# A change to a kernel

A Trainium2 kernel in raw Bass. Each change is traced through the code before it is run; then its result is given, and at the end why.

## The inputs

From the reference program:

~~~python
kernel_name = 'mk_early_fusion_d2_tok_img1024_r4_685913'
~~~

The reference program's inputs, by name, type and shape:

~~~text
x: float32 [16, 3, 96, 96]
txt: float32 [16, 128, 256]
L0_tok_cls_token: float32 [1, 1, 256]
L0_tok_cls_pos_embedding: float32 [1, 1, 256]
L0_tok_ln1_g: float32 [768]
L0_tok_ln1_b: float32 [768]
L0_tok_W: float32 [768, 256]
L0_tok_bias: float32 [256]
L0_tok_ln2_g: float32 [256]
L0_tok_ln2_b: float32 [256]
L0_attn_W_in: float32 [256, 560]
L0_attn_b_in: float32 [560]
L0_attn_A_log: float32 [16]
L0_attn_W_out: float32 [256, 256]
L0_attn_b_out: float32 [256]
L0_ffn_macro_w: float32 [256, 4]
L0_ffn_micro_w: float32 [4, 256, 2]
L0_ffn_gate_w: float32 [8, 256, 512]
L0_ffn_up_w: float32 [8, 256, 512]
L0_ffn_down_w: float32 [8, 512, 256]
L1_attn_Wq: float32 [256, 256]
L1_attn_bq: float32 [256]
L1_attn_Wk: float32 [256, 256]
L1_attn_bk: float32 [256]
L1_attn_Wv: float32 [256, 256]
L1_attn_bv: float32 [256]
L1_attn_Wf: float32 [256, 256]
L1_attn_bf: float32 [256]
L1_ffn_w1: float32 [4, 256, 1024]
L1_ffn_b1: float32 [4, 1024]
L1_ffn_w2: float32 [4, 1024, 256]
L1_ffn_b2: float32 [4, 256]
L1_ffn_wr: float32 [256, 4]
L1_ffn_br: float32 [4]
~~~

## The kernel

This version passes the check below. Parts that the changes do not touch are left out, as marked.

~~~python
from contextlib import ExitStack
import numpy as np
import concourse.bass as bass
from concourse import mybir
F32 = mybir.dt.float32
BF16 = mybir.dt.bfloat16
F16 = mybir.dt.float16
I32 = mybir.dt.int32
U32 = mybir.dt.uint32
ALU = mybir.AluOpType
ACT = mybir.ActivationFunctionType
AX = mybir.AxisListType.X
AXS = [mybir.AxisListType.X, mybir.AxisListType.XY]
P = 128
BATCH, TEXT, D = 16, 128, 256
GRID, PATCH, CH = 6, 16, 3
IMG = GRID * GRID + 1
SEQ = IMG + TEXT
PDIM = PATCH * PATCH * CH
PC = PDIM // P
KC = D // P
PER = 3
IT = -(-BATCH // PER)
IROWS = PER * IMG
IPAD = 112
LAST = BATCH - PER * (IT - 1)
NT = BATCH + IT
PB = IT * PER
NS = 16
SG = 3
SB = PB // SG
# ... lines 32 to 35 left out
E1, F1, TOPK = 4, 1024, 2
# ... lines 37 to 42 left out
HF = F1 // F0
W1N = KC * F1 + (F1 // P) * D
# ... lines 45 to 53 stand in the diff
PIECES = (2, 3)
NFULL = -(-BATCH * SEQ // P)
NCST = 3 * P + NT + 4 * NT + 4 * NFULL + SLOT1 + NT + TOPK * NT + 3
NCOL = 22
NWS = KC * (96 + D + D + 12)
XW0 = G0 * E0 * W0N
CW = 1024
# ... lines 61 to 67 left out
NR = G0 + G0 * E0
AHEAD = 2
SAT = 17.0
SIDE = KC * SEQ
# ... lines 72 to 76 left out
    def take(self, shape, dt=F32):
        n = int(np.prod(shape))
        words = n if dt not in (BF16, F16) else ceil_even(n) // 2
        assert self.at + words <= self.words, (self.at, words, self.words)
        ap = self.t[:, self.at:self.at + words]
        self.at += ceil_even(words)
        if dt != F32:
            ap = ap.bitcast(dt)
        if len(shape) == 1:
            return ap
        names = "abcdef"[:len(shape)]
        kw = {c: s for c, s in zip(names[1:], shape[1:])}
        return ap.rearrange(f"p ({' '.join(names)}) -> p {' '.join(names)}", **kw)
class Chain:
    def __init__(self, eng, sem):
        self.eng, self.sem, self.n, self.loop = eng, sem, 0, None
    def link(self, ins):
        ins.then_inc(self.sem, 1)
        if self.loop is None:
            self.n += 1
            self.eng.wait_ge(self.sem, self.n)
        else:
            self.loop[1] += 1
            self.eng.wait_ge(self.sem, self.loop[0] * self.loop[2] + (self.n + self.loop[1]))
    def begin(self, i, per):
        self.loop = [i, 0, per]
    def end(self, trips):
# ... lines 104 to 110 stand in the diff
    pairs = (n - 3 - apart) // 2
    body(0, 0, 0)
# ... lines 113 to 118 left out
def known(i, value):
    return isinstance(i, int) and i == value
def batch_cols(view, t, rows):
# ... lines 122 to 124 left out
    part = view[:, :, bass.ds((t - BATCH) * (PER * SEQ), PER * SEQ)]
# ... lines 126 to 130 left out
def build(nc, txt, patches, wtok, cols, rows_a, consts, pe_table, wsmall, w0, wattn, rows_f, w1, wsmall1,
          b2rows, out):
    with ExitStack() as ctx:
        def sb(name, shape, dt=F32):
            return ctx.enter_context(nc.sbuf_tensor(name, shape, dt))
        def sem(name):
            return ctx.enter_context(nc.semaphore(name))
        h = sb("h", [P, NT, D])
        XW, YW = G0 * E0 * W0N, 16800
        X = sb("X", [P, XW])
        Y = sb("Y", [P, YW])
# ... lines 142 to 147 left out
        onesf = sb("onesf", [P, P])
# ... lines 149 to 176 left out
        PS = ctx.enter_context(nc.psum_tensor("PS", [P, 8, 512], F32))
# ... lines 178 to 183 left out
        k_ident = cst[:, 0:P]
# ... lines 185 to 196 left out
        c_bz, c_bq, c_bk = ccols[:, 12:14], ccols[:, 14:16], ccols[:, 16:18]
# ... lines 198 to 239 left out
        assert rd.at <= NT * PAY1
        ra1 = Region(Y, YW)
# ... lines 242 to 248 stand in the diff
        w1l = ra1.take([W1W], F16)
        xnt = X[:, XW - BATCH * D:XW].rearrange("p (t n) -> p t n", t=BATCH)
        XNT_LOAD = ((XW - BATCH * D) // CW - 2) // 2
        rl = Region(wsm, NWS)
        rowsF = rl.take([2, D])
        small1 = rl.take([NSM1])
        wr1 = small1[:, 0:4 * KC].rearrange("p (k e) -> p k e", k=KC)
        c_b1c = small1[:, 4 * KC:4 * KC + (F1 // P) * E1]
# ... lines 257 to 263 stand in the diff
        b2all = end.take([E1, D])
        rest1 = end.take([E1, D])
        rx = Region(X, XE)
        xnF = rx.take([IT + 2, D])
        xTi = rx.take([KC, PB * IMG])
        xTb = rx.take([2, KC, SEQ])
        qkT = rx.take([2, 2, KC, SEQ])
# ... lines 271 to 282 stand in the diff
        early = Region(X, XE, rg.at)
        inrow1, intile1 = early.take([TOPK * NT, P], BF16), early.take([TOPK * NT, 3, SLOT1], BF16)
# ... lines 285 to 287 left out
        x1in = rg.take([2, 2, PAY1])
        y1buf = rg.take([2, 2, D])
        x1h, x1l = rg.take([2, KC, T1], F16), rg.take([2, KC, T1], F16)
# ... lines 291 to 297 stand in the diff
            return w0x[:, 2 * n * CW:(2 * n + 1) * CW]
        def w0_low(n):
            return w0x[:, (2 * n + 1) * CW:2 * (n + 1) * CW]
# ... lines 301 to 324 left out
        w0_loaded = [sem(f"w0_loaded{i}") for i in range(XW // CW // 2)]
# ... lines 326 to 350 left out
        stage_free = sem("stage_free")
        w_high = sem("w_high")
        stats_ready = sem("stats_ready")
# ... lines 354 to 388 left out
        prep_copied = sem("prep_copied")
        prep_psum = sem("prep_psum")
# ... lines 391 to 394 left out
        attn_loaded = sem("attn_loaded")
# ... lines 396 to 398 left out
        q_psum = sem("q_psum")
        k_psum = sem("k_psum")
        v_psum = sem("v_psum")
        rope_mul = sem("rope_mul")
        rope_done = sem("rope_done")
        v_copied = sem("v_copied")
        s_psum = sem("s_psum")
        s_max = sem("s_max")
        max_negated = sem("max_negated")
        p_exp = sem("p_exp")
# ... lines 409 to 416 stand in the diff
        small1_loaded = sem("small1_loaded")
# ... lines 418 to 420 left out
        gb_split = sem("gb_split")
        c_psum = sem("c_psum")
# ... lines 423 to 448 left out
        def store_image(engine, i):
# ... lines 450 to 452 left out
            engine.dma_start(pieces(out[i:BATCH:PER, 0:IMG, :]), pieces(image)).then_inc(out_written, 16)
        def store_out(sp):
# ... lines 455 to 457 left out
            sp.wait_ge(out_written, 16 * (1 + PER))
        def pe_count(pe, done):
            pe.wait_ge(choice_ready, done + 1)
# ... lines 461 to 464 left out
        def row_pieces(done):
            first, last = ACT_ROWS[done], (1 + done) * NT
            step = -(-(last - first) // PIECES[done])
            return [(c, min(c + step, last)) for c in range(first, last, step)]
        def act_rows(act, done, inrow):
            act.wait_ge(rows_known, done + 1)
# ... lines 471 to 526 left out
        def positions(dve, chain, choices, tiles, done, inrow, intile, unit):
# ... lines 528 to 605 left out
            from_, to = (tok[:, i, 0:tiles] for i in (1, 2))
# ... lines 607 to 646 left out
        def pe_experts0(pe):
# ... lines 648 to 652 left out
            def products_in(i, s, w_, slot):
                if s == 0:
                    pe.wait_ge(x_lo, i + 1)
                for u in range(2):
                    n = 0
                    for k in range(KC):
                        off = in_w0(s * W0N + (u * KC + k) * F0)
# ... lines 660 to 807 left out
        def pe_experts1(pe, meanwhile):
# ... lines 809 to 815 left out
            def products_in(i, s, w_, slot):
# ... lines 817 to 821 left out
                for c in range(4):
                    n = 0
                    for k in range(KC):
                        off = (s * KC + k) * F0 + c * P
# ... lines 826 to 830 left out
            def product_out(i, s, w_):
# ... lines 832 to 834 left out
                for a in range(tiles_of(i)):
                    for c in range(4):
                        off = KC * F1 + (4 * s + c) * D
# ... lines 838 to 846 left out
            def tile(i, slot, j):
                w_ = weights(i)
# ... lines 849 to 852 left out
                if not known(i, 0):
                    last = held[1] if slot == 1 or isinstance(i, int) and held[0] == i - 1 else weights(i - 1)
# ... lines 855 to 864 left out
            w_ = weights(n)
# ... lines 866 to 875 left out
        def act_experts1(act):
            def split_x(i, slot):
                act.wait_ge(x1_tr, i + 1)
                to, from_ = x_parts(i, x1h, slot)
# ... lines 880 to 962 left out
        def pool_slots1(pool):
            pool.wait_ge(rows_stored, 96)
            pool.wait_ge(source_ready, 2)
            def gather(n):
# ... lines 967 to 970 left out
                nc.gpsimd.indirect_dma_start(
                    out=x1in[:, u % 2, n - first_tile(u), :], out_offset=None, in_=xs1,
                    in_offset=bass.IndirectOffsetOnAxis(ap=source[:, n:n + 1], axis=0)).then_inc(x1_in[u % 2], 16)
# ... lines 974 to 987 left out
        def sp_rest(sp):
# ... lines 989 to 1000 left out
            sp.dma_start(wqk, wattn[:, 0:2 * KC * D]).then_inc(attn_loaded, 16)
            for i, w_ in enumerate((wvx, wfx)):
# ... lines 1003 to 1009 stand in the diff
                sp.wait_ge(y_out[k], 16 * ((SLOT0 + 1 - k) // 2))
            for k, parts in enumerate(BACK):
                for t, n, step in parts:
                    tiles = slice(t, t + (n - 1) * step + 1, step)
# ... lines 1014 to 1017 left out
        def act_rest(act, roots, normal):
# ... lines 1019 to 1028 left out
            act.wait_ge(w0_split, XW // CW)
# ... lines 1030 to 1033 left out
        def pe_rest(pe):
            pe_count(pe, 0)
            pe_slots(pe, 0, NT, SLOT0, inrow0, intile0)
            pe.wait_ge(w0_split, XW // CW)
# ... lines 1038 to 1046 left out
        def dve_rest(dve, chain, scales, inverse_roots):
            raw, tmp = rc[:, :, :], rb[:, :, :]
            dve.wait_ge(stats_ready, NT)
# ... lines 1050 to 1086 left out
        def sp_attention(sp):
            sp.wait_ge(h_loaded[2], 16 * len(BACK[2]))
            sp.dma_start(b2all.rearrange("p a n -> p (a n)"), b2rows.broadcast_to([P, E1 * D])).then_inc(b2_loaded, 16)
            with sp.Fori(0, W1W // CW // 2) as n:
                for k in range(2):
                    sp.wait_ge(stage_free, 2 * n + (k + 1))
                    sp.dma_start(stage[:, k, :], w1[:, bass.ds((2 * n + k) * CW, CW)]).then_inc(stage_full[k], 16)
# ... lines 1094 to 1107 stand in the diff
                for k in range(KC):
                    ins = nc.tensor.transpose(PS[:, IMAGE_BANK[n], k * P:(k + 1) * P], xnF[:, 2 + n, k * P:(k + 1) * P],
                                              k_ident)
# ... lines 1111 to 1117 left out
            def text(b, slot):
# ... lines 1119 to 1121 left out
                for k in range(KC):
                    ins = nc.tensor.transpose(PS[:, 7, k * P:(k + 1) * P], xnF[:, slot, k * P:(k + 1) * P], k_ident)
# ... lines 1124 to 1144 stand in the diff
                pe.wait_ge(rope_done, 2 * b + 2)
                for o_, q0, q1, k1 in ((0, IMG, SEQ, SEQ), (SEQ, 0, IMG, IMG)):
# ... lines 1147 to 1150 left out
            def transpose_p(b, slot):
                pe.wait_ge(p_normed, b + 1)
                if known(b, 0):
                    pe.wait_ge(xTi_copied, 2)
                nc.tensor.transpose(PS[:, 4, 0:P], pA[:, IMG:SEQ], k_ident)
# ... lines 1156 to 1209 stand in the diff
            project(0, 0)
            image(1)
            text(1, 1)
# ... lines 1213 to 1235 stand in the diff
            def image(n):
                act.wait_ge(xi_tr, n + 1)
                nc.scalar.activation(xTi[:, :, n * IROWS:(n + 1) * IROWS],
                                     PS[:, IMAGE_BANK[n], 0:KC * P].rearrange("p (k r) -> p k r", k=KC)[:, :, 0:IROWS],
                                     ACT.Copy).then_inc(xTi_copied, 1)
            def beside(n):
                nc.scalar.activation(xTi[:, :, n * IROWS:(n + 1) * IROWS],
                                     PS[:, 7, BESIDE:BESIDE + KC * P].rearrange("p (k r) -> p k r", k=KC)[:, :, 0:IROWS],
                                     ACT.Copy).then_inc(xTi_copied, 1)
            def text(b, slot):
                act.wait_ge(xn_tr, AHEAD + NF + b + 1)
                if isinstance(b, int) and 4 <= b < IT + 2:
                    beside(b - 2)
                nc.scalar.activation(xTb[:, slot, :, IMG:SEQ], PS[:, 7, 0:KC * P].rearrange("p (k r) -> p k r", k=KC),
                                     ACT.Copy).then_inc(xTb_copied, 1)
            def exps(b):
                act.wait_ge(s_max, b + 1)
                nc.scalar.activation(nmax, smax, ACT.Copy, scale=-SCALE).then_inc(max_negated, 1)
                act.wait_ge(max_negated, b + 1)
                nc.scalar.activation(pA, sA1, ACT.Exp, bias=nmax[:, 0:1], scale=SCALE, accum_out=psum_[:, 0:1])
                nc.scalar.activation(pB[0:IMG, :], sB1[0:IMG, :], ACT.Exp, bias=nmax[0:IMG, 1:2], scale=SCALE,
# ... lines 1257 to 1292 stand in the diff
        def pool_attention(pool):
            pool.wait_ge(attn_loaded, 96)
            def image(b):
                if b % PER == 0:
                    pool.wait_ge(xTi_copied, b // PER + 1)
                if b >= 2:
                    pool.wait_ge(k_psum, b - 1)
                    pool.wait_ge(v_psum, b - 1)
                nc.gpsimd.tensor_copy(xTb[:, b % 2, :, 0:IMG], xTi[:, :, b * IMG:(b + 1) * IMG]).then_inc(xTb_image, 1)
            def rope(b):
                for i in range(2):
                    pool.wait_ge(rope_mul, 2 * b + i + 1)
                    nc.gpsimd.tensor_tensor(qkT[:, b % 2, i], tcos[:, i], tsin[:, i], ALU.add).then_inc(rope_done, 1)
            def bias(b):
                pool.wait_ge(xn_ready, NF + b + 1)
                nc.gpsimd.tensor_tensor(h[:, b, :], h[:, b, :], rowsF[:, 1, :], ALU.add).then_inc(bf_added, 1)
            def low(n):
                k = n % 2
                pool.wait_ge(w_high, len(BY_ACT) + n + 1)
                nc.gpsimd.tensor_tensor(w1l[:, n * CW:(n + 1) * CW], stage[:, k, :], w1h[:, n * CW:(n + 1) * CW],
                                        ALU.subtract).then_inc(stage_free, 1)
            def image_bias(n):
                pool.wait_ge(xi_ready, n + 1)
                nc.gpsimd.tensor_tensor(h[:, BATCH + n, :], h[:, BATCH + n, :], rowsF[:, 1, :], ALU.add)\
                    .then_inc(bi_added, 1)
# ... lines 1318 to 1323 stand in the diff
                if b < BATCH - 1:
                    rope(b + 1)
# ... lines 1326 to 1333 stand in the diff
                for i in tiles:
                    nc.vector.bn_stats(stats[:, i, 0, :], h[:, i, :]).then_inc(back_stats, 1)
            def moments_back(t, n, tiles, counted, meanwhile=None):
# ... lines 1337 to 1341 left out
            def norm(b, t, slot):
                dve.wait_ge(xn_tr, NF + b + 1)
                nc.vector.tensor_scalar(xnF[:, slot:slot + 1, :], h[:, bass.ds(t, 1), :], mv[:, bass.ds(t, 1), 0],
                                        rstd[:, bass.ds(t, 1)], ALU.subtract, ALU.mult).then_inc(xn_ready, 1)
            def norm_image(n):
# ... lines 1347 to 1368 stand in the diff
                chain.link(nc.vector.tensor_tensor_reduce(sA1, PS[:, 3, 0:SEQ], k_mask, 1.0, -3e38, ALU.add, ALU.max, smax[:, 0:1]))
                nc.vector.tensor_reduce(smax[0:IMG, 1:2], sB1[0:IMG, :], AX, ALU.max).then_inc(s_max, 1)
            def normalise_p(b, slot):
                dve.wait_ge(p_exp, b + 1)
                chain.link(nc.vector.reciprocal(rsum[:, slot, :], psum_))
# ... lines 1374 to 1380 stand in the diff
                if b in IMAGE_BASE:
                    t = BATCH + IMAGE_BASE.index(b)
                    nc.vector.tensor_scalar(raw1[0:IROWS, :, t:t + 1], PS[0:IROWS, 6, PAY1:PAY1 + E1].unsqueeze(2),
# ... lines 1384 to 1394 stand in the diff
            dve.wait_ge(attn_loaded, 96)
            chain.link(nc.vector.memset(k_mask[:, 0:IMG], 0.0))
# ... lines 1397 to 1405 left out
            moments_back(1, BATCH + 1, (1, 2, 3, BATCH + 1), 6)
            norm_image(1)
# ... lines 1408 to 1436 stand in the diff
                    e, half = divmod(TOPS_IN.index(b), 2)
# ... lines 1438 to 1444 stand in the diff
                chain.link(nc.vector.tensor_tensor(old, over(mv[:, :, 0], E1), over_experts(sums1[:, 0:E1]), ALU.mult))
                chain.link(nc.vector.tensor_tensor(old, old, over_experts(sums1[:, E1:2 * E1]), ALU.add))
                chain.link(nc.vector.tensor_tensor(raw1, raw1, old, ALU.add))
# ... lines 1448 to 1484 stand in the diff
            for t, n in ((0, 8), (8, 8), (BATCH, IT)):
# ... lines 1486 to 1489 left out
        def act_layer1(act, roots, normal):
# ... lines 1491 to 1500 left out
            act.wait_ge(stage_free, AHEAD + W1W // CW)
            act_rows(act, 1, inrow1)
            act.wait_ge(c_psum, 2)
# ... lines 1504 to 1508 left out
            for i in range(1, PER):
# ... lines 1510 to 1526 stand in the diff
                    for n, (g_, w_) in enumerate(((gbh, w1h), (gbh, w1l), (gbl, w1h))):
                        left = g_[:, e * (F1 // P) + c:e * (F1 // P) + c + 1].broadcast_to([P, P])
                        ins = nc.tensor.matmul(PS[:, 6, 0:D], left, w_[:, off:off + D], start=(first and c == 0 and n == 0),
                                               stop=(last and c == F1 // P - 1 and n == 2))
                return ins
            def biases_rest():
# ... lines 1533 to 1544 stand in the diff
            biases_rest()
# ... lines 1546 to 1551 left out
            def meanwhile():
                biases_sum(3, False, True).then_inc(c_psum, 1)
            pe_experts1(pe, meanwhile)
        def pool_layer1(pool):
# ... lines 1556 to 1562 stand in the diff
            def off_mean():
                chain.link(nc.vector.tensor_tensor(l2, over(mv[:, :, 0], E1), over_experts(sums1[:, 0:E1]), ALU.mult))
# ... lines 1565 to 1574 left out
            dve.wait_ge(w_high, len(BY_ACT) + W1W // CW)
# ... lines 1576 to 1594 left out
        def _(sp):
# ... lines 1596 to 1603 left out
            sp.dma_start(rows.rearrange("p a n -> p (a n)"), rows_a.broadcast_to([P, 6 * D])).then_inc(rows_loaded, 16)
# ... lines 1605 to 1609 left out
            for m in range(XW // CW // 2):
# ... lines 1611 to 1613 left out
                to = X[:, at + 2 * CW:at + 4 * CW] if m < XW // CW // 2 - 1 else stage.rearrange("p a n -> p (a n)")
                sp.dma_start(to, w0[:, at:at + 2 * CW]).then_inc(w0_loaded[m], 16)
# ... lines 1616 to 1670 left out
        def _(act):
# ... lines 1672 to 1715 left out
            def copy_text(i):
                act.wait_ge(text_tr, i + 1)
                src = PS[:, i % 4, :].rearrange("p (b k r) -> p k b r", b=2, k=KC)
                to = xT[:, :, 2 * i * SEQ:2 * (i + 1) * SEQ].rearrange("p k (b s) -> p k b s", s=SEQ)[:, :, :, IMG:SEQ]
                nc.scalar.activation(to, src, ACT.Copy).then_inc(text_copied, 1)
            def move_text(n):
                g, b = n // 2, PER * (n % 2)
                act.wait_ge(bcd_psum, n + 1)
                for to, q in ((sD, 2), (sC, 1)):
                    part = to[32 * g:32 * g + 32, b * SEQ:(b + PER) * SEQ].rearrange("p (b s) -> p b s", s=SEQ)[:, :, IMG:SEQ]
# ... lines 1726 to 2226 left out
~~~

## The check

Each version is built for the chip and then run in the instruction-level simulator with its race detector on. The run must end, and the outputs must be finite and agree with the reference within bounds. A version can fail by a data race, a semaphore race, a deadlock, NaN or inf, wrong values, a read of memory that it has not written, or a refusal by the build. The simulator fills memory that was never written with NaN and refuses most reads of bytes that still belong to an earlier tile. The race detector takes semaphore waits and drains, with what follows from them, as order. Queue order serves between TensorE's matmuls and transposes, except in the row-tile case below; on another engine it does not order a compute instruction's write after an earlier compute instruction's read, whatever the distance. It also counts as data races, when nothing orders them, two engines on one PSUM bank and 32-partition quadrant, reads included; two matmuls from different row tiles of one tiling mode into one bank and quadrant; and two Pool instructions in which different Q7 cores both read or both write the same 16 partitions, the cores being counted from each operand's start partition. A wait on an engine's compute instruction covers its earlier compute instructions. Most reads of SBUF or PSUM bytes last written under another tensor's name are refused, padding included.

## Change 1, to the kernel above

~~~diff
--- before.py
+++ after.py
@@ -45,9 +45,10 @@
 W1W = E1 * W1N
 PAY0 = D + E0
 PAY1 = D + E1
+PAYV = PAY1 + E1
+HALF = PAY1 // 2
 TOKENS = NT * P
 BACK = (((0, 2, BATCH),), ((1, 3, 1), (BATCH + 1, 1, 1)), ((4, BATCH - 4, 1), (BATCH + 2, IT - 2, 1)))
-IMAGE_BIAS = 8
 BESIDE = 2 * P
 PADS, PETAB = 4, 5
 ACT_ROWS = (6, 12)
@@ -104,7 +105,7 @@
         assert self.loop[1] == self.loop[2], self.loop
         self.n += trips * self.loop[2]
         self.loop = None
-C_BANKS = (0, 5)
+C_BANKS = (0, 1)
 def tile_rows(t):
     return P if t < BATCH else IROWS if t < NT - 1 else LAST * IMG
 def pipelined(eng, n, body, apart=0):
@@ -242,7 +243,7 @@
         pay1 = ra1.take([NT, PAY1])
         wqk = ra1.take([2 * KC * D])
         wq, wk = (wqk[:, i * KC * D:(i + 1) * KC * D].rearrange("p (k n) -> p k n", k=KC) for i in range(2))
-        wvx, wfx = ra1.take([KC, PAY1]), ra1.take([KC, PAY1])
+        wvx, wfx = ra1.take([KC, PAYV]), ra1.take([KC, PAY1])
         tab = ra1.take([NATT - 4 * KC * D])
         k_cos, k_sin, k_nsin = (tab[:, i * SEQ:(i + 1) * SEQ] for i in range(3))
         k_causal, k_mask = tab[:, 3 * SEQ:3 * SEQ + P], tab[:, 3 * SEQ + P:4 * SEQ + P]
@@ -257,7 +258,7 @@
         c_br = small1[:, NSM1 - E1:NSM1]
         gb1 = rl.take([(F1 // P) * E1])
         gbh, gbl = rl.take([(F1 // P) * E1], F16), rl.take([(F1 // P) * E1], F16)
-        sums1, bfT = rl.take([2 * E1]), rl.take([KC])
+        sums1, bT = rl.take([2 * E1]), rl.take([2, KC])
         XE = XW - W1W // 2 - 2 * E1 * D
         end = Region(X, XW, XE)
         w1h = end.take([W1W], F16)
@@ -271,12 +272,11 @@
         qT, kT = qkT[:, :, 0], qkT[:, :, 1]
         tcos = rx.take([2, KC, SEQ])
         tsin = rx.take([2, KC, SEQ])
-        vb = rx.take([2, 2, D])
+        vb = rx.take([2, 2, PAY1])
         sA1, sB1 = rx.take([SEQ]), rx.take([IMG])
         pA, pB = rx.take([SEQ]), rx.take([IMG])
-        pT1, pT2 = rx.take([P]), rx.take([SEQ])
-        oTb = rx.take([KC, P])
-        oTi = rx.take([KC, PB * IMG])
+        pT1, pT2 = rx.take([P]), rx.take([P])
+        pTi = rx.take([PER, IROWS])
         nmax, smax, psum_ = (rx.take([2]) for _ in range(3))
         rsum = rx.take([2, 2])
         rg = Region(X, XE)
@@ -291,7 +291,7 @@
         h1Th, h1Tl = rg.take([2, 4, T1], F16), rg.take([2, 4, T1], F16)
         assert early.at <= rg.at
         csum = rg.take([D])
-        wfT = tcos.rearrange("p i k s -> p (i k s)")[:, 0:KC * D].rearrange("p (k n) -> p k n", k=KC)
+        wfT, wvT = (v.rearrange("p i k s -> p (i k s)")[:, 0:KC * D].rearrange("p (k n) -> p k n", k=KC) for v in (tcos, tsin))
         base1, part1, raw1 = rc[:, 0:4, :], rc[:, 4:8, :], rc[:, 8:12, :]
         w0x = X[:, :].bitcast(F16)
         def w0_high(n):
@@ -409,8 +409,6 @@
         p_normed = sem("p_normed")
         pt_psum = sem("pt_psum")
         pt_copied = sem("pt_copied")
-        ot_psum = sem("ot_psum")
-        ot_copied = sem("ot_copied")
         pr_psum = sem("pr_psum")
         bf_added = sem("bf_added")
         h3_added = sem("h3_added")
@@ -1003,7 +1001,7 @@
                 from_ = wattn[:, (2 + i) * KC * D:(3 + i) * KC * D]
                 sp.dma_start(w_[:, :, 0:D], from_.rearrange("p (k n) -> p k n", k=KC)).then_inc(attn_loaded, 16)
             sp.dma_start(tab, wattn[:, 4 * KC * D:NATT]).then_inc(attn_loaded, 16)
-            sp.dma_start(wvx[:, :, D:PAY1], wsmall1[:, 0:KC * E1].rearrange("p (k e) -> p k e", k=KC)).then_inc(attn_loaded, 16)
+            sp.dma_start(wvx[:, :, PAY1:PAYV], wsmall1[:, 0:KC * E1].rearrange("p (k e) -> p k e", k=KC)).then_inc(attn_loaded, 16)
             sp.dma_start(rowsF.rearrange("p a n -> p (a n)"), rows_f.broadcast_to([P, 2 * D])).then_inc(attn_loaded, 16)
             sp.dma_start(small1, wsmall1).then_inc(small1_loaded, 16)
             for k in range(2):
@@ -1094,14 +1092,22 @@
         def heads(eng, body):
             for b in range(BATCH):
                 body(b, b % 2)
+        def bias_out(pe, e):
+            n = 0
+            for c in range(F1 // P):
+                off = e * W1N + KC * F1 + c * D
+                for g_, w_ in ((gbh, w1h), (gbh, w1l), (gbl, w1h)):
+                    left = g_[:, e * (F1 // P) + c:e * (F1 // P) + c + 1].broadcast_to([P, P])
+                    ins = nc.tensor.matmul(PS[:, C_BANKS[e // 2], (e % 2) * D:(e % 2 + 1) * D], left,
+                                           w_[:, off:off + D], start=(n == 0), stop=(n == 3 * (F1 // P) - 1))
+                    n += 1
+            if e % 2:
+                ins.then_inc(c_psum, 1)
         IMAGE_BANK = (6, 4)
-        OUT_BANK = (0, 1, 2, 7, 3, 4)
         IMAGE_BASE = range(4, 4 + IT)
         TOPS_IN = (4, 5, 6, 7, 10, 11, 14)
-        PR_TEXT = [b + 1 for b in range(BATCH - 2)] + [BATCH + 2, BATCH + 4]
-        PR_IMAGE = (BATCH - 1, BATCH, BATCH + 1, BATCH + 3, BATCH + 5, BATCH + 6)
-        H3_TEXT = [b + 1 for b in range(BATCH - 2)] + [BATCH + 1, BATCH + 4]
-        H3_IMAGE = (BATCH - 1, BATCH, BATCH + 2, BATCH + 3, BATCH + 5, BATCH + 6)
+        ADDED_TEXT = [b + 1 + b // PER for b in range(BATCH)]
+        ADDED_IMAGE = [(PER + 1) * (n + 1) for n in range(IT - 1)] + [NT]
         def pe_attention(pe):
             def image(n):
                 pe.wait_ge(xi_ready, n + 1)
@@ -1124,21 +1130,23 @@
                 if isinstance(b, int) and 4 <= b < IT + 2:
                     ins = beside(b - 2)
                 ins.then_inc(xn_tr, 1)
-            def project(b, slot):
+            def project(b, slot, between=None):
                 pe.wait_ge(xTb_copied, b + 1)
                 pe.wait_ge(xTb_image, b + 1)
                 wait_from(pe, v_copied, b)
                 for bank, w_, done in ((0, wq, q_psum), (1, wk, k_psum)):
                     for k in range(KC):
-                        nc.tensor.matmul(PS[0:IMG, bank, SIDE:SIDE + P], xTb[:, slot, k, 0:IMG],
-                                         wvx[:, k, bank * P:(bank + 1) * P], start=(k == 0), stop=(k == KC - 1))
+                        nc.tensor.matmul(PS[0:IMG, bank, SIDE:SIDE + HALF], xTb[:, slot, k, 0:IMG],
+                                         wvx[:, k, bank * HALF:(bank + 1) * HALF], start=(k == 0), stop=(k == KC - 1))
                     for m in range(KC):
                         for k in range(KC):
                             ins = nc.tensor.matmul(PS[:, bank, m * SEQ:(m + 1) * SEQ], w_[:, k, m * P:(m + 1) * P],
                                                    xTb[:, slot, k, :], start=(k == 0), stop=(k == KC - 1))
                     ins.then_inc(done, 1)
+                if between:
+                    between()
                 for k in range(KC):
-                    ins = nc.tensor.matmul(PS[:, 2, 0:PAY1], xTb[:, slot, k, IMG:SEQ], wvx[:, k, :],
+                    ins = nc.tensor.matmul(PS[:, 2, 0:PAYV], xTb[:, slot, k, IMG:SEQ], wvx[:, k, :],
                                            start=(k == 0), stop=(k == KC - 1))
                 ins.then_inc(v_psum, 1)
             def scores(b, slot):
@@ -1156,54 +1164,63 @@
                 nc.tensor.transpose(PS[0:IMG, 4, P + IMG:P + SEQ], pA[:, 0:IMG], k_ident)
                 nc.tensor.transpose(PS[0:IMG, 4, P:P + IMG], pB[0:IMG, :], k_ident[0:IMG, 0:IMG]).then_inc(pt_psum, 1)
             def values(b, slot):
-                if known(b, 0):
-                    pe.wait_ge(prep_copied, 3)
+                if b == 0:
+                    pe.wait_ge(prep_copied, 4)
                 pe.wait_ge(pt_copied, b + 1)
                 pe.wait_ge(v_copied, b + 1)
-                for m in range(KC):
-                    nc.tensor.matmul(PS[:, 5, m * SEQ:(m + 1) * SEQ], vb[0:IMG, slot, 1, m * P:(m + 1) * P], pT2[0:IMG, :],
-                                     start=True, stop=False)
-                    ins = nc.tensor.matmul(PS[:, 5, m * SEQ + IMG:(m + 1) * SEQ], vb[:, slot, 0, m * P:(m + 1) * P], pT1,
-                                           start=False, stop=True)
-                ins.then_inc(ot_psum, 1)
-            def out_text(b, slot):
-                pe.wait_ge(ot_copied, 2 * b + 2)
                 if b:
-                    pe.wait_ge(h3_added, H3_TEXT[b - 1])
-                for m in range(KC):
-                    ins = nc.tensor.matmul(PS[:, 6, 0:PAY1], oTb[:, m, :], wfx[:, m, :], start=(m == 0), stop=(m == KC - 1))
+                    pe.wait_ge(h3_added, ADDED_TEXT[b - 1])
+                nc.tensor.matmul(PS[:, 6, 0:PAY1], pT2[0:IMG, :], vb[0:IMG, slot, 1, :], start=True, stop=False)
+                ins = nc.tensor.matmul(PS[:, 6, 0:PAY1], pT1, vb[:, slot, 0, :], start=False, stop=True)
                 if b in IMAGE_BASE:
                     n = IMAGE_BASE.index(b)
                     pe.wait_ge(xTi_copied, n + 1)
                     for k in range(KC):
-                        ins = nc.tensor.matmul(PS[0:IROWS, 6, PAY1:PAY1 + E1], xTi[:, k, n * IROWS:(n + 1) * IROWS], wr1[:, k, :],
+                        ins = nc.tensor.matmul(PS[0:IROWS, 6, PAY1:PAYV], xTi[:, k, n * IROWS:(n + 1) * IROWS], wr1[:, k, :],
                                                start=(k == 0), stop=(k == KC - 1))
                 ins.then_inc(pr_psum, 1)
-            def out_image(n):
-                r = tile_rows(BATCH + n)
-                for m in range(KC):
-                    ins = nc.tensor.matmul(PS[0:r, OUT_BANK[n], 0:PAY1], oTi[:, m, n * IROWS:n * IROWS + r], wfx[:, m, :],
-                                           start=(m == 0), stop=(m == KC - 1))
-                ins.then_inc(pr_psum, 1)
+                n, part = b // PER, b % PER
+                if part == 0 and n:
+                    pe.wait_ge(h3_added, ADDED_IMAGE[n - 1])
+                last = part == PER - 1 or b == BATCH - 1
+                ins = nc.tensor.matmul(PS[0:IROWS, 5, 0:PAY1], pTi[0:IMG, part, :], vb[0:IMG, slot, 1, :],
+                                       start=(part == 0), stop=last)
+                if last:
+                    ins.then_inc(pr_psum, 1)
             def prepare_logits():
                 pe.wait_ge(attn_loaded, 96)
                 pe.wait_ge(small1_loaded, 16)
-                for c in range(KC):
-                    for m in range(KC):
-                        nc.tensor.transpose(PS[:, 3, (c * KC + m) * P:(c * KC + m + 1) * P], wfx[:, m, c * P:(c + 1) * P],
-                                            k_ident)
-                for c in range(KC):
-                    ins = nc.tensor.matmul(PS[:, 5, c:c + 1], rowsF[0:1, 1, c * P:(c + 1) * P], onesf[0:1, 0:1],
-                                           start=True, stop=True)
+                for bank, w_ in ((3, wfx), (2, wvx)):
+                    for c in range(KC):
+                        for m in range(KC):
+                            nc.tensor.transpose(PS[:, bank, (c * KC + m) * P:(c * KC + m + 1) * P], w_[:, m, c * P:(c + 1) * P],
+                                                k_ident)
+                for i in range(2):
+                    for c in range(KC):
+                        ins = nc.tensor.matmul(PS[:, 5, i * KC + c:i * KC + c + 1], rowsF[0:1, i, c * P:(c + 1) * P],
+                                               onesf[0:1, 0:1], start=True, stop=True)
                 ins.then_inc(prep_psum, 1)
                 pe.wait_ge(prep_copied, 2)
-                lefts = [lambda c: wfT[:, c, 0:P], lambda c: wfT[:, c, P:D], lambda c: onesf[:, :],
-                         lambda c: bfT[:, c:c + 1].broadcast_to([P, P])]
+                lefts = [lambda c: wfT[:, c, 0:P], lambda c: wfT[:, c, P:D], lambda c: onesf[:, :]]
                 for n, left in enumerate(lefts):
                     for c in range(KC):
                         ins = nc.tensor.matmul(PS[:, 5, 8 + n * E1:8 + (n + 1) * E1], left(c), wr1[:, c, :],
                                                start=(c == 0), stop=(c == KC - 1))
                 ins.then_inc(prep_psum, 1)
+                pe.wait_ge(prep_copied, 3)
+                for k in range(KC):
+                    for m in range(KC):
+                        nc.tensor.matmul(PS[:, k, 0:PAY1], wvT[:, m, k * P:(k + 1) * P], wfx[:, m, :],
+                                         start=(m == 0), stop=(m == KC - 1))
+                for m in range(KC):
+                    nc.tensor.matmul(PS[:, 2, 0:PAY1], bT[:, 0, m:m + 1].broadcast_to([P, P]), wfx[:, m, :],
+                                     start=(m == 0), stop=False)
+                nc.tensor.matmul(PS[:, 2, 0:D], onesf[0:1, :], rowsF[0:1, 1, :], start=False, stop=False)
+                for c in range(KC):
+                    ins = nc.tensor.matmul(PS[:, 2, D:PAY1], bT[:, 1, c:c + 1].broadcast_to([P, P]), wr1[:, c, :],
+                                           start=False, stop=(c == KC - 1))
+                ins.then_inc(prep_psum, 1)
+                pe.wait_ge(prep_copied, 4)
             prepare_logits()
             image(0)
             text(0, 0)
@@ -1213,23 +1230,17 @@
             def batch(b, slot):
                 scores(b, slot)
                 if b < BATCH - 1:
-                    project(b + 1, 1 - slot)
+                    project(b + 1, 1 - slot, lambda: transpose_p(b, slot))
                 else:
                     pe.wait_ge(v_copied, BATCH)
-                    for n in range(3):
-                        out_image(n)
-                transpose_p(b, slot)
-                if not known(b, 0):
-                    out_text(b - 1, 1 - slot)
-                if not (isinstance(b, int) and b >= BATCH - 2):
+                    pe.wait_ge(gb_split, 1)
+                    pe.wait_ge(stage_free, AHEAD + 2 * W1N // CW)
+                    bias_out(pe, 0)
+                    transpose_p(b, slot)
+                if b < BATCH - 2:
                     text(b + 2, slot)
                 values(b, slot)
             heads(pe, batch)
-            out_image(3)
-            out_text(BATCH - 1, 1)
-            pe.wait_ge(s_max, BATCH)
-            out_image(4)
-            out_image(5)
         def act_attention(act, roots):
             act.wait_ge(small1_loaded, 16)
             nc.scalar.activation(gb1, c_b1c, ACT.Gelu).then_inc(gb_ready, 1)
@@ -1257,36 +1268,47 @@
                                      accum_out=psum_[0:IMG, 1:2]).then_inc(p_exp, 1)
             def copy_pt(b):
                 act.wait_ge(pt_psum, b + 1)
+                part = b % PER
+                nc.scalar.activation(pT2[0:IMG, :], PS[0:IMG, 4, P + IMG:P + SEQ], ACT.Copy)
                 nc.scalar.activation(pT1, PS[:, 4, 0:P], ACT.Copy)
-                nc.scalar.activation(pT2[0:IMG, :], PS[0:IMG, 4, P:P + SEQ], ACT.Copy).then_inc(pt_copied, 1)
-            def copy_ot(b):
-                act.wait_ge(ot_psum, b + 1)
-                o_ = PS[:, 5, 0:KC * SEQ].rearrange("p (k r) -> p k r", k=KC)
-                nc.scalar.activation(oTb, o_[:, :, IMG:SEQ], ACT.Copy).then_inc(ot_copied, 1)
-                nc.scalar.activation(oTi[:, :, bass.ds(b * IMG, IMG)], o_[:, :, 0:IMG], ACT.Copy).then_inc(ot_copied, 1)
+                nc.scalar.activation(pTi[0:IMG, part, part * IMG:(part + 1) * IMG], PS[0:IMG, 4, P:P + IMG], ACT.Copy)\
+                    .then_inc(pt_copied, 1)
+            def copy_v(b, slot):
+                act.wait_ge(v_psum, b + 1)
+                nc.scalar.activation(vb[:, slot, 0, :], PS[:, 2, 0:PAY1], ACT.Copy)
+                nc.scalar.activation(vb[0:IMG, slot, 1, :].rearrange("p (c n) -> p c n", c=2), PS[0:IMG, 0:2, SIDE:SIDE + HALF],
+                                     ACT.Copy)
+                nc.scalar.activation(base1[:, :, b:b + 1], PS[:, 2, PAY1:PAYV].unsqueeze(2), ACT.Copy).then_inc(v_copied, 1)
             def chunk(n, k, j):
                 act.wait_ge(stage_full[k], 16 * (j + 1))
                 nc.scalar.activation(w1h[:, bass.ds(n * CW, CW)], stage[:, k, :], ACT.Copy).then_inc(w_high, 1)
             act.wait_ge(prep_psum, 3)
             nc.scalar.activation(wfT.rearrange("p k n -> p (k n)"), PS[:, 3, 0:KC * D], ACT.Copy)
-            nc.scalar.activation(bfT, PS[:, 5, 0:KC], ACT.Copy).then_inc(prep_copied, 1)
+            nc.scalar.activation(wvT.rearrange("p k n -> p (k n)"), PS[:, 2, 0:KC * D], ACT.Copy)
+            nc.scalar.activation(bT.rearrange("p i k -> p (i k)"), PS[:, 5, 0:2 * KC], ACT.Copy).then_inc(prep_copied, 1)
             act.wait_ge(prep_psum, 4)
             nc.scalar.activation(wfx[:, :, D:PAY1], PS[:, 5, 8:8 + KC * E1].rearrange("p (k e) -> p k e", k=KC), ACT.Copy)
-            nc.scalar.activation(sums1, PS[:, 5, 8 + KC * E1:8 + (KC + 2) * E1], ACT.Copy).then_inc(prep_copied, 1)
+            nc.scalar.activation(sums1[:, 0:E1], PS[:, 5, 8 + KC * E1:8 + (KC + 1) * E1], ACT.Copy).then_inc(prep_copied, 1)
+            act.wait_ge(prep_psum, 5)
+            nc.scalar.activation(wvx[:, :, 0:PAY1], PS[:, 0:KC, 0:PAY1], ACT.Copy)
+            nc.scalar.activation(rowsF[:, 1, :], PS[:, 2, 0:D], ACT.Copy)
+            nc.scalar.activation(sums1[:, E1:2 * E1], PS[:, 2, D:PAY1], ACT.Copy).then_inc(prep_copied, 1)
             roots(0, BATCH + 1)
             image(0)
             text(0, 0)
             roots(1, BATCH + 1)
             image(1)
             text(1, 1)
+            copy_v(0, 0)
             def run(b, slot, j):
                 if known(b, 2):
                     roots(4, NT - 4)
                 exps(b)
                 copy_pt(b)
-                if not (isinstance(b, int) and b >= BATCH - 2):
+                if b < BATCH - 1:
+                    copy_v(b + 1, 1 - slot)
+                if b < BATCH - 2:
                     text(b + 2, slot)
-                copy_ot(b)
                 chunk(b, slot, j)
             for b in range(BATCH):
                 run(b, b % 2, b // 2)
@@ -1318,6 +1340,7 @@
             image(0)
             image(1)
             rope(0)
+            pool.wait_ge(prep_copied, 4)
             bias(0)
             bias(1)
             for b in range(BATCH):
@@ -1326,8 +1349,8 @@
                 if b < BATCH - 2:
                     image(b + 2)
                     bias(b + 2)
-                if IMAGE_BIAS <= b < IMAGE_BIAS + IT:
-                    image_bias(b - IMAGE_BIAS)
+                if 1 <= b <= IT:
+                    image_bias(b - 1)
                 low(b)
         def dve_attention(dve, chain, inverse_roots):
             def stats_of(tiles):
@@ -1347,22 +1370,19 @@
                 t = BATCH + n
                 nc.vector.tensor_scalar(xnF[:, 2 + n, :], h[:, t, :], mv[:, t, 0:1], rstd[:, t:t + 1],
                                         ALU.subtract, ALU.mult).then_inc(xi_ready, 1)
+            def rope_of(b, i):
+                bank, bias, done = ((0, c_bq, q_psum), (1, c_bk, k_psum))[i]
+                dve.wait_ge(done, b + 1)
+                for m in range(KC):
+                    nc.vector.scalar_tensor_tensor(out=tcos[:, i, m, :], in0=PS[:, bank, m * SEQ:(m + 1) * SEQ],
+                                                   scalar=bias[:, m:m + 1], in1=k_cos, op0=ALU.add, op1=ALU.mult)
+                    ins = nc.vector.scalar_tensor_tensor(
+                        out=tsin[:, i, m, :], in0=PS[:, bank, (1 - m) * SEQ:(2 - m) * SEQ],
+                        scalar=bias[:, 1 - m:2 - m], in1=k_sin if m else k_nsin, op0=ALU.add, op1=ALU.mult)
+                ins.then_inc(rope_mul, 1)
             def rope(b):
-                for i, (bank, bias, done) in enumerate(((0, c_bq, q_psum), (1, c_bk, k_psum))):
-                    dve.wait_ge(done, b + 1)
-                    for m in range(KC):
-                        nc.vector.scalar_tensor_tensor(out=tcos[:, i, m, :], in0=PS[:, bank, m * SEQ:(m + 1) * SEQ],
-                                                       scalar=bias[:, m:m + 1], in1=k_cos, op0=ALU.add, op1=ALU.mult)
-                        ins = nc.vector.scalar_tensor_tensor(
-                            out=tsin[:, i, m, :], in0=PS[:, bank, (1 - m) * SEQ:(2 - m) * SEQ],
-                            scalar=bias[:, 1 - m:2 - m], in1=k_sin if m else k_nsin, op0=ALU.add, op1=ALU.mult)
-                    ins.then_inc(rope_mul, 1)
-            def copy_v(b, slot):
-                dve.wait_ge(v_psum, b + 1)
-                nc.vector.tensor_copy(base1[:, :, bass.ds(b, 1)], PS[:, 2, D:PAY1].unsqueeze(2))
-                nc.vector.tensor_tensor(vb[:, slot, 0, :], PS[:, 2, 0:D], rowsF[:, 0, :], ALU.add)
-                nc.vector.tensor_tensor(vb[0:IMG, slot, 1, :].rearrange("p (c n) -> p c n", c=2), PS[0:IMG, 0:2, SIDE:SIDE + P],
-                                        rowsF[0:IMG, 0, :].rearrange("p (c n) -> p c n", c=2), ALU.add).then_inc(v_copied, 1)
+                for i in range(2):
+                    rope_of(b, i)
             def maxima(b):
                 dve.wait_ge(s_psum, b + 1)
                 nc.vector.tensor_tensor(sB1[0:IMG, :], PS[0:IMG, 3, SEQ:SEQ + IMG], k_causal[0:IMG, 0:IMG], ALU.add)
@@ -1374,7 +1394,7 @@
                 nc.vector.tensor_scalar(pB[0:IMG, :], pB[0:IMG, :], rsum[0:IMG, slot, 1:2], None, ALU.mult).then_inc(p_normed, 1)
             def add_text(b, slot):
                 dve.wait_ge(bf_added, b + 1)
-                dve.wait_ge(pr_psum, PR_TEXT[b])
+                dve.wait_ge(pr_psum, ADDED_TEXT[b])
                 hb = h[:, bass.ds(b, 1), :]
                 whole = rsum[:, slot, 0:1]
                 nc.vector.tensor_scalar(part1[:, :, bass.ds(b, 1)], PS[:, 6, D:PAY1].unsqueeze(2), whole, None, ALU.mult)
@@ -1384,11 +1404,12 @@
                                             newt[0:IROWS, t:t + 1], None, ALU.mult)
                 nc.vector.scalar_tensor_tensor(out=hb, in0=PS[:, 6, 0:D].unsqueeze(1), scalar=whole, in1=hb,
                                                op0=ALU.mult, op1=ALU.add).then_inc(h3_added, 1)
-                dve.wait_ge(h3_added, H3_TEXT[b])
+                dve.wait_ge(h3_added, ADDED_TEXT[b])
                 nc.vector.bn_stats(stats[:, bass.ds(b, 1), 0, :], hb).then_inc(stats_ready, 1)
             chain.link(nc.vector.memset(smax[:, :], 0.0))
             chain.link(nc.vector.memset(psum_[:, :], 1.0))
             chain.link(nc.vector.memset(raw1, 0.0))
+            chain.link(nc.vector.memset(pTi[0:IMG, :, :], 0.0))
             dve.wait_ge(gb_ready, 1)
             chain.link(nc.vector.tensor_copy(gbh, gb1))
             nc.vector.tensor_tensor(gbl, gb1, gbh, ALU.subtract).then_inc(gb_split, 1)
@@ -1408,29 +1429,31 @@
             norm(1, 1, 1)
             dve.wait_ge(attn_loaded, 96)
             rope(0)
-            copy_v(0, 0)
             rest_ = list(range(4, BATCH)) + list(range(BATCH + 2, NT))
             dve.wait_ge(h_loaded[2], 16 * len(BACK[2]))
             stats_of(rest_[0:4])
             def batch(b, slot):
-                if known(b, 2):
+                if b == 2:
                     moments_back(4, NT - 4, rest_, NT, lambda: maxima(2))
                 else:
                     maxima(b)
-                if not (isinstance(b, int) and b >= BATCH - 2):
+                if b:
+                    add_text(b - 1, 1 - slot)
+                normalise_p(b, slot)
+                if b < BATCH - 2:
                     norm(b + 2, b + 2, slot)
-                if known(b, 0):
+                if b == 0:
                     stats_of(rest_[4:10])
-                if isinstance(b, int) and 2 <= b < IT:
+                if 2 <= b < IT:
                     norm_image(b)
-                normalise_p(b, slot)
-                if not known(b, BATCH - 1):
-                    rope(b + 1)
-                    copy_v(b + 1, 1 - slot)
-                if known(b, 0):
+                rope_of(b + 1, 0)
+                if b % PER == 0 and b:
+                    add_image(b // PER - 1)
+                rope_of(b + 1, 1)
+                if b % PER == 0 and b:
+                    stats_image(b // PER - 1)
+                if b == 0:
                     stats_of(rest_[10:])
-                if not known(b, 0):
-                    add_text(b - 1, 1 - slot)
                 if b == IMAGE_BASE[0] - 1:
                     chain.link(nc.vector.tensor_tensor(newt, var, rstd, ALU.mult))
                 if b in TOPS_IN:
@@ -1438,7 +1461,8 @@
                     dve.wait_ge(w_high, len(BY_ACT) + W1N // CW * e + half + 1)
                     top_of_half(e, half)
             def logit_base():
-                dve.wait_ge(prep_copied, 3)
+                dve.wait_ge(prep_copied, 4)
+                dve.wait_ge(v_copied, BATCH)
                 old = ra[:, 0:4, :]
                 text = slice(0, BATCH)
                 chain.link(nc.vector.tensor_tensor(raw1[:, :, text], base1[:, :, text], over(newt, E1)[:, :, text], ALU.mult))
@@ -1448,37 +1472,38 @@
             def add_image(n):
                 r = tile_rows(BATCH + n)
                 dve.wait_ge(bi_added, n + 1)
-                dve.wait_ge(pr_psum, PR_IMAGE[n])
+                dve.wait_ge(pr_psum, ADDED_IMAGE[n])
                 hb = h[0:r, BATCH + n, :]
                 to = raw1[0:r, :, BATCH + n:BATCH + n + 1]
-                nc.vector.tensor_tensor(to, PS[0:r, OUT_BANK[n], D:PAY1].unsqueeze(2), to, ALU.add)
-                nc.vector.tensor_tensor(hb, PS[0:r, OUT_BANK[n], 0:D], hb, ALU.add).then_inc(h3_added, 1)
-                dve.wait_ge(h3_added, H3_IMAGE[n])
+                add = [to, hb]
+                for old, new in zip(add, (PS[0:r, 5, D:PAY1].unsqueeze(2), PS[0:r, 5, 0:D])):
+                    ins = nc.vector.tensor_tensor(old, new, old, ALU.add)
+                ins.then_inc(h3_added, 1)
+            def stats_image(n):
+                dve.wait_ge(h3_added, ADDED_IMAGE[n])
                 nc.vector.bn_stats(stats[:, BATCH + n, 0, :], h[:, BATCH + n, :]).then_inc(stats_ready, 1)
-            def moments_text(tiles):
-                for t in tiles:
+            def moments(last):
+                for t in [*range(last), *range(BATCH, NT - 1)]:
                     ins = nc.vector.bn_aggr(mv[:, t, :], stats[:, t, 0, :])
-                return ins
+                chain.link(ins)
             for b in range(BATCH - 1):
                 batch(b, b % 2)
             maxima(BATCH - 1)
+            add_text(BATCH - 2, 0)
             normalise_p(BATCH - 1, 1)
-            add_image(0)
-            add_image(1)
-            add_text(BATCH - 2, 0)
+            add_image(IT - 2)
+            stats_image(IT - 2)
             logit_base()
-            add_image(2)
-            dve.wait_ge(stats_ready, NT + BATCH - 2)
-            moments_text(range(BATCH - 2))
-            add_image(3)
+            dve.wait_ge(stats_ready, 2 * NT - 2)
+            moments(BATCH - 1)
             add_text(BATCH - 1, 1)
-            add_image(4)
-            add_image(5)
+            add_image(IT - 1)
+            stats_image(IT - 1)
             text = slice(0, BATCH)
             chain.link(nc.vector.tensor_tensor(raw1[:, :, text], raw1[:, :, text], part1[:, :, text], ALU.add))
         def sp_layer1(sp):
             for t, n in ((0, BATCH), (BATCH, IT)):
-                sp.wait_ge(h3_added, H3_TEXT[BATCH - 1] if t == 0 else H3_IMAGE[IT - 1])
+                sp.wait_ge(h3_added, ADDED_TEXT[BATCH - 1] if t == 0 else ADDED_IMAGE[IT - 1])
                 sp.dma_start(sum1[t * P:(t + n) * P].rearrange("(t p) n -> p t n", p=P), h[:, t:t + n, :])\
                     .then_inc(sum_based, 16)
             sp.wait_ge(pay_ready, 2)
@@ -1510,17 +1535,6 @@
                 store_image(nc.scalar, i)
         def pe_layer1(pe):
             pe.wait_ge(small1_loaded, 16)
-            def biases_out(first):
-                for e in (first, first + 1):
-                    n = 0
-                    for c in range(F1 // P):
-                        off = e * W1N + KC * F1 + c * D
-                        for g_, w_ in ((gbh, w1h), (gbh, w1l), (gbl, w1h)):
-                            left = g_[:, e * (F1 // P) + c:e * (F1 // P) + c + 1].broadcast_to([P, P])
-                            ins = nc.tensor.matmul(PS[:, C_BANKS[first // 2], (e % 2) * D:(e % 2 + 1) * D], left,
-                                                   w_[:, off:off + D], start=(n == 0), stop=(n == 3 * (F1 // P) - 1))
-                            n += 1
-                ins.then_inc(c_psum, 1)
             def biases_sum(e, first, last):
                 for c in range(F1 // P):
                     off = e * W1N + KC * F1 + c * D
@@ -1533,12 +1547,10 @@
                 pe.wait_ge(b2_loaded, 16)
                 for e in range(E1):
                     nc.tensor.matmul(PS[:, 6, 0:D], onesf[0:1, :], b2all[0:1, e, :], start=False, stop=False)
-            pe.wait_ge(stage_free, AHEAD + 2 * W1N // CW)
-            pe.wait_ge(gb_split, 1)
-            pe.wait_ge(h3_added, H3_IMAGE[0])
-            biases_out(0)
+            bias_out(pe, 1)
             pe.wait_ge(stage_free, AHEAD + W1W // CW)
-            biases_out(2)
+            bias_out(pe, 2)
+            bias_out(pe, 3)
             pe_count(pe, 1)
             biases_sum(0, True, False)
             biases_sum(1, False, False)
@@ -1556,7 +1568,7 @@
             pool_slots1(pool)
         def dve_layer1(dve, chain, scales):
             dve.wait_ge(stats_ready, 2 * NT)
-            for t in range(BATCH - 2, NT):
+            for t in (BATCH - 1, NT - 1):
                 ins = nc.vector.bn_aggr(mv[:, t, :], stats[:, t, 0, :])
             chain.link(ins)
             lg, l2 = ra[:, 0:4, :], ra[:, 4:8, :]
~~~

### Trace

1. The diff, hunk by hunk.
- Constants: `PAYV`, `HALF`; `C_BANKS` becomes `(0, 1)`; `IMAGE_BIAS` goes.
- Regions: `wvx` is wider, `bT` replaces `bfT`, `vb` is `[2, 2, PAY1]`, `pTi` replaces `oTb`/`oTi`, and `wvT` lies over `tsin`.
- Semaphores: `ot_psum` and `ot_copied` go.
- SP: router columns of `wvx` move to `PAY1:PAYV`.
- PE: `bias_out`, new count tables, `project(..., between)`, `values` writing banks 6 and 5 directly, a third preparation stage on banks 0, 1 and 2.
- ACT: `copy_v` arrives from DVE, `copy_pt` writes `pTi`, preparation copies grow.
- Pool: waits `prep_copied` 4; image bias runs at trips 1 to 6.
- DVE: `copy_v` leaves, `rope_of` is split, `add_image` moves into the loop.
- Layer 1: expert bias products are reordered.

2. Space. SEQ = 37 + 128 = 165 and PAY1 = 260, so PAYV = 264 and HALF = 130. Y holds 22·260 = 5720, 1024, 528, 520, the tables, and 8192 words of `w1l`. The printed table slices reach 4·165 + 128 = 788. The sum is 16772 words (67088 bytes) against 16800 (67200 bytes), if `NATT` ends where those slices do; its line is left out. In X, 256 + 1332 words go and 334 arrive, beside 16 more for `vb`. In PSUM, `SIDE + HALF` = 330 + 130 = 460, inside a 512-word bank. Space holds on these figures.

3. Is the fold correct? `wvT` and `wfT` come from banks 2 and 3. `wvT[:, m, k*P:(k+1)*P]` times `wfx[:, m, :]` gives Wv·[Wf | Wf·Wr] in banks 0 and 1, and ACT copies `PS[:, 0:KC, 0:PAY1]` into `wvx`. The bias row accumulates bv·wfx, then the final bias over 0:D, then its router product over D:PAY1, all after one `start` over 0:260. The softmax rows sum to one, so a constant added to `h` replaces the value bias. Pool's `prep_copied` 4 wait orders the new `rowsF[:, 1, :]` before `bias(0)`. The stages wait on `prep_psum` 3, 4, 5 and `prep_copied` 2, 3, 4 alternately. The arithmetic stands. Who last read banks 0 to 2 in layer 0 is in lines left out.

4. Counts. `ADDED_TEXT` gives 1, 2, 3, 5, ... and 21 for b = 15; `ADDED_IMAGE` is 4, 8, 12, 16, 20, 22. PE: text 0, 1, 2 give `pr_psum` 1, 2, 3, image 0 gives 4, text 3 gives 5. DVE: trip 3 runs `add_text(2)` to 3 and `add_image(0)` to 4; trip 4 takes `add_text(3)` to 5. The end is 19, 20, 21, 22. `stats_ready` before `moments` is 22 + 15 + 5 = 42 = 2·NT − 2. All agree.

5. Can trip 3 deadlock? PE `values(3)` waits `h3_added` 4, and DVE gets there after `rope_of(4, 0)`, needing `q_psum` 5. PE raised that in `project(4)`, before `values(3)`. The Pool bias for image 0 happened at trip 1. At the end, `add_image(5)` needs `pr_psum` 22 from `values(15)`, whose bank 5 was released at trip 15's part 0 or earlier. Progress is possible.

6. Reuse of `pTi`, `pT1`, `pT2`, `vb`. `copy_pt(b)` waits `pt_psum`, raised after `values(b-1)` in PE's in-order stream. `copy_v(b+1)` waits `v_psum` b + 2, after `values(b-1)` read that slot. The zeroing of `pTi` on DVE precedes `p_normed` 1, which PE awaits before `pt_psum` 1. Those pairs are ordered.

7. PSUM bank sharing by the moved `copy_v`. ACT now runs:
`act.wait_ge(v_psum, b + 1)` and then a read of `PS[0:IMG, 0:2, SIDE:SIDE + HALF]`, banks 0 and 1, partitions 0 to 36, quadrants 0 and 1.
DVE's `rope_of` waits only `dve.wait_ge(done, b + 1)`, with `done` being `q_psum` or `k_psum`, and reads `PS[:, bank, m * SEQ:(m + 1) * SEQ]` in bank 0 or 1 on all partitions. Is one ordered with the other? Disjoint columns do not help: the Trainium skill's PSUM page says ScalarE-read with VectorE-read on one bank and quadrant collides.

8. Trip for b = 0 of the prologue. PE's `project(0, 0)` raises `q_psum` 1, `k_psum` 1, then `v_psum` 1, with no wait on `rope_mul` between. ACT reaches `copy_v(0, 0)` after `text(1, 1)`. DVE reaches `rope(0)` after `norm(1, 1, 1)` and `attn_loaded`. ACT waits on no increment made after DVE's rope reads. DVE's rope waits on nothing from `copy_v`. The pair is unordered.

9. A middle trip, b = 5. PE: `project(6)` raises `q_psum` 7 and `k_psum` 7, runs `transpose_p(5)` after `p_normed` 6, then the value products and `v_psum` 7. DVE: `normalise_p(5)` raises `p_normed` 6, then `norm(7)`, `norm_image(5)`, `rope_of(6, 0)` and `rope_of(6, 1)`. ACT: `copy_pt(5)`, then `copy_v(6)` on `v_psum` 7. The only DVE event behind `v_psum` 7 is `p_normed` 6, which comes before the rope reads. The reverse direction needs DVE to wait on `v_copied`, which first appears in `logit_base`. `rope_done`, awaited by PE in `scores(6)`, is later than `v_psum` 7. So every trip up to `copy_v(15)` has ACT and DVE reading banks 0 and 1 unordered. The former DVE `copy_v` stood behind `rope` on the same engine; the move lost that.

10. Remaining places. `bias_out(pe, 0)` writes bank 0 after `v_copied` 16 and after `scores(15)` awaited `rope_done`, so both readers have finished. Bank 2 is read only by ACT in the loop, bank 5 and 6 only by DVE there, bank 4 and 7 by ACT. `base1` is read after `dve.wait_ge(v_copied, BATCH)`. No second fault shows in these.

11. Weighing. Space, counts, the folded algebra and liveness all hold on the printed lines. The fault is the ACT value copy against the DVE rope reads in banks 0 and 1, quadrants 0 and 1, met first at `copy_v(0, 0)` against `rope(0)` and repeated each batch. No wait in either direction closes it, and the check counts reads against reads. The forecast is a PSUM bank race report.

Verdict before the run: it fails with a data race (chance of passing: 6 in 100).

### Result

The version failed with a data race.

~~~text
PsumBankConflict: PSUM bank conflict (core 0): Activation READ(PS) and the earlier DVE READ(PS) both use PSUM bank 0, partitions 0-31, and nothing orders them: the earlier instruction is DVE instruction #534 and engine Activation is only synchronized with DVE instructions through #530.
Prior Instruction I-9252 : DVE TensorScalarPtr out=[dt.float32@X_set+6185:[[24576, 128], [1, 165]]] in=[dt.float32@PS_set:[[4096, 128], [1, 165]], dt.float32@ccols_set+14:[[22, 128], [1, 1]], dt.float32@Y_set+7957:[[16800, 128], [1, 165]]] op0=AluOpType.add reverse0=False op1=AluOpType.mult reverse1=False apply_transpose=False is_tensor_scalar_addr=False is_scalar_tensor_tensor=True is_tensor_tensor_scan=False negate_second_output=False  update:S[rope_mul]++1
Current Instruction I-1575 : ACT Activation out=[dt.float32@X_set+6940:[[24576, 37], [1, 260]]] in=[dt.float32@PS_set+330:[[4096, 37], [512, 2], [1, 130]], 0, 1, 0] func=ActivationFunctionType.Copy 
~~~

## Trying a fix

Steps 7 to 9 found this: `I-1575` is `copy_v(0, 0)`, `I-9252` closes `rope_of(0, 0)`. A `rope_mul` wait on ACT closes it. Separately, `add_image(0)` in trip 3 now precedes `add_text(4)`, whose `tensor_scalar` overwrites that tile's `raw1` sum; the store must add.

~~~diff
--- before.py
+++ after.py
@@ -1276,4 +1276,5 @@
             def copy_v(b, slot):
                 act.wait_ge(v_psum, b + 1)
+                act.wait_ge(rope_mul, 2 * b + 2)
                 nc.scalar.activation(vb[:, slot, 0, :], PS[:, 2, 0:PAY1], ACT.Copy)
                 nc.scalar.activation(vb[0:IMG, slot, 1, :].rearrange("p (c n) -> p c n", c=2), PS[0:IMG, 0:2, SIDE:SIDE + HALF],
@@ -1401,6 +1402,7 @@
                 if b in IMAGE_BASE:
                     t = BATCH + IMAGE_BASE.index(b)
-                    nc.vector.tensor_scalar(raw1[0:IROWS, :, t:t + 1], PS[0:IROWS, 6, PAY1:PAY1 + E1].unsqueeze(2),
-                                            newt[0:IROWS, t:t + 1], None, ALU.mult)
+                    to = raw1[0:IROWS, :, t:t + 1]
+                    nc.vector.scalar_tensor_tensor(out=to, in0=PS[0:IROWS, 6, PAY1:PAY1 + E1].unsqueeze(2),
+                                                   scalar=newt[0:IROWS, t:t + 1], in1=to, op0=ALU.mult, op1=ALU.add)
                 nc.vector.scalar_tensor_tensor(out=hb, in0=PS[:, 6, 0:D].unsqueeze(1), scalar=whole, in1=hb,
                                                op0=ALU.mult, op1=ALU.add).then_inc(h3_added, 1)
~~~

`rope_mul` reaches 2b + 2 after both ropes of batch b, and their DVE path needs only earlier ACT work, so no cycle appears. The next rope follows `project(b + 1)`, which likely awaits `v_copied` through the left-out `wait_from`. The added `raw1` term starts from the memset zeros or `add_image(0)`, in either order. No space or count changes. A fault in left-out lines remains the main risk. Chance of passing: 80 in 100.

The patched version passed the check.

The run confirms that the wait orders the ACT reads behind both ropes and leaves no deadlock; the patched version was not run on a chip. It orders more than needed: the first bank 2 copy waits too, though the line could stand after it, just before the read of banks 0 and 1. The `raw1` hunk follows from the printed order, but no run tested it alone.

## Why change 1 failed

The check counts two engines on one PSUM bank and 32-partition quadrant as a race when nothing orders them, reads included. Before the change DVE did this copy itself, behind `rope` on the same engine. The Trainium skill's PSUM page measures ScalarE-read with VectorE-read there as a collision with wrong data, disjoint columns included, so on a chip the reads could return wrong data if they meet in time (not run).

The trace in hindsight. The forecast was right, by the right cause. Steps 7 and 8 decided it: the banks and quadrants, then the prologue pair. One statement of step 9 is false: "The only DVE event behind `v_psum` 7 is `p_normed` 6". PE's stream also holds `h3_added` 5 from `values(4)` and, through Pool, `rope_done` 12 from `scores(5)`; `p_normed` 6 is the latest, and it still precedes the rope reads of batch 6. The same step is too narrow where it says that the reverse direction needs a DVE wait on `v_copied`: the wait for `p_exp` 7 in `normalise_p(6)` also puts DVE behind `copy_v(6)`, but only in trip 6, after the rope reads of batch 6. The message's Y+7957 agrees with step 2: its first four terms sum to 7792, and 7792 + 165 = 7957. Step 3 left open who last read banks 0 to 2 in layer 0, and step 2 the value of `NATT`; the pass of the patched version shows that neither makes a fault under this check. The trace counted `add_image(0)` in trip 3 but did not ask what `add_text(4)`, run in trip 5, does to the same `raw1` tile: its `tensor_scalar` overwrote the sum. No run's message shows that loss.

To carry over. When a PSUM access moves from one engine to another, list every access of the other engines to that bank and 32-partition quadrant, reads and writes alike, and find the wait or drain that orders each, since accesses that shared an engine before may now meet.
